# A change to a kernel

A Trainium2 kernel in Tile. Each change is traced through the code before it is run; then its result is given, and at the end why.

## The inputs

From the reference program:

~~~python
kernel_name = 'mk_seq_postln_d1_jaxref_r4_00c25b'
~~~

The reference program's inputs, by name, type and shape:

~~~text
L0_attn_hidden_states: float32 [8, 1024, 256]
L0_attn_Wq: float32 [256, 256]
L0_attn_bq: float32 [256]
L0_attn_Wk: float32 [256, 256]
L0_attn_bk: float32 [256]
L0_attn_Wv: float32 [256, 256]
L0_attn_bv: float32 [256]
L0_attn_Wo: float32 [256, 256]
L0_attn_bo: float32 [256]
L0_attn_gru_const: float32 [1, 16, 1, 1]
L0_attn_gru_W: float32 [8, 16]
L0_attn_gru_b: float32 [8]
L0_attn_rel_embed: float32 [80, 16]
L0_ffn_Wr: float32 [8, 256]
L0_ffn_W1: float32 [8, 256, 1024]
L0_ffn_b1: float32 [8, 1024]
L0_ffn_W2: float32 [8, 1024, 256]
L0_ffn_b2: float32 [8, 256]
L0_ffn_fw1: float32 [256, 1024]
L0_ffn_fb1: float32 [1024]
L0_ffn_fw2: float32 [1024, 256]
L0_ffn_fb2: float32 [256]
~~~

## The kernel

This version passes the check below.

~~~python
import math
from contextlib import ExitStack
import numpy as np
import concourse.bass as bass
import concourse.tile as tile
from concourse import mybir
from concourse.masks import make_identity
from concourse._compat import with_exitstack
F32 = mybir.dt.float32
BF16 = mybir.dt.bfloat16
I32 = mybir.dt.int32
AF = mybir.ActivationFunctionType
ALU = mybir.AluOpType
AX = mybir.AxisListType
PSUM = bass.MemoryType.PSUM
DRAM = bass.MemoryType.DRAM
P = 128
H, D = 16, 16
NG, HG = 4, 4
E = H * D
NE, TOP_K = 8, 2
FF = 1024
NBUCKET, MAX_DIST = 80, 200
CH = 512
NEAR = 2
EDGE = (NEAR + 1) * P - 1
STRIP = 2 * EDGE + 2
WIN = (2 * NEAR + 1) * P
FAR_ROW, SHIFT_ROW = D, D + 8
EPS = 1e-5
def bucket_of(rel):
    rel = np.asarray(rel, np.int32)
    nb = NBUCKET // 2
    exact = nb // 2
    dist = np.abs(rel)
    large = np.log(np.maximum(dist, 1).astype(np.float32) / np.float32(exact))
    large = large / np.float32(math.log(MAX_DIST / exact)) * np.float32(nb - exact)
    large = np.minimum((np.float32(exact) + large).astype(np.int32), nb - 1)
    return (rel > 0) * nb + np.where(dist < exact, dist, large)
def capacity(tokens):
    return max(int(1.25 * (tokens * TOP_K / NE)), 4)
def fallback_rows(tokens):
    return max(-(-(tokens - capacity(tokens)) // P) * P, P)
@with_exitstack
def tile_attention_moe(
    ctx: ExitStack,
    tc: tile.TileContext,
    x: bass.AP,
    wq: bass.AP,
    wk: bass.AP,
    wv: bass.AP,
    wo: bass.AP,
    bq: bass.AP,
    kcl: bass.AP,
    kcr: bass.AP,
    bv: bass.AP,
    gru_w: bass.AP,
    gru_b: bass.AP,
    gru_c: bass.AP,
    rel: bass.AP,
    wr: bass.AP,
    w1: bass.AP,
    b1: bass.AP,
    w2: bass.AP,
    b2: bass.AP,
    fw1: bass.AP,
    fw2: bass.AP,
    fb2: bass.AP,
    out: bass.AP,
):
    nc = tc.nc
    B, N, _ = x.shape
    T = B * N
    NI = N // P
    NCH = N // CH
    IPC = CH // P
    NK = E // P
    NF = FF // P
    CAP = capacity(T)
    assert CAP % P == 0 and N % CH == 0
    FB0 = NE * CAP
    ROWS = FB0 + fallback_rows(T)
    NT = T // P
    keep = ctx.enter_context(tc.tile_pool(name="keep", bufs=1))
    dram = ctx.enter_context(tc.tile_pool(name="dram", bufs=1, space=DRAM))
    x1d = dram.tile([T, E], F32, name="x1d")
    xd = dram.tile([ROWS, E], F32, name="xd")
    yd = dram.tile([ROWS, E], F32, name="yd")
    ident = keep.tile([P, P], F32, name="ident")
    make_identity(nc, ident)
    slot_i = [keep.tile([P, NT], I32, name=f"slot_i{k}") for k in range(TOP_K)]
    wgt = [keep.tile([P, NT], F32, name=f"wgt{k}") for k in range(TOP_K)]
    n_fell = keep.tile([P, 1], I32, name="n_fell")
    neghalf = keep.tile([P, NI], F32, name="neghalf")
    nc.vector.memset(neghalf, -0.5)
    def layernorm(ypool, ys, outs, tag):
        n = len(ys)
        mv = ypool.tile([P, n, 2], F32, tag=f"mv{tag}", name="mv")
        for t, y in enumerate(ys):
            st = ypool.tile([P, 6], F32, tag=f"st{tag}", name="st")
            nc.vector.bn_stats(st, y)
            nc.vector.bn_aggr(mv[:, t, :], st)
        rstd = ypool.tile([P, n], F32, tag=f"rstd{tag}", name="rstd")
        nc.vector.tensor_scalar(rstd, mv[:, :, 1], EPS, None, ALU.add)
        rs = ypool.tile([P, n], F32, tag=f"rs{tag}", name="rs")
        nc.gpsimd.tensor_tensor(rs, rstd, neghalf[:, :n], ALU.pow)
        for t, (y, o) in enumerate(zip(ys, outs)):
            nc.vector.tensor_scalar(
                o, y, mv[:, t, 0:1], rs[:, t : t + 1], ALU.subtract, ALU.mult
            )
    with ExitStack() as at:
        cst = at.enter_context(tc.tile_pool(name="cst", bufs=1))
        perb = at.enter_context(tc.tile_pool(name="perb", bufs=2))
        once = at.enter_context(tc.tile_pool(name="once", bufs=1))
        work = at.enter_context(tc.tile_pool(name="work", bufs=2))
        rt = at.enter_context(tc.tile_pool(name="rt", bufs=1))
        ps_s = at.enter_context(tc.tile_pool(name="ps_s", bufs=2, space=PSUM))
        ps_1 = at.enter_context(tc.tile_pool(name="ps_1", bufs=3, space=PSUM))
        ps_o = at.enter_context(tc.tile_pool(name="ps_o", bufs=1, space=PSUM))
        def bank(name):
            return ps_1.tile([P, CH], F32, tag="bank", name=name)
        def load_x(b):
            xt = perb.tile([P, NI, E], F32, tag="xt", name=f"xt{b}")
            nc.sync.dma_start(out=xt, in_=x[b].rearrange("(t p) e -> p t e", p=P))
            return xt
        xt_first = load_x(0)
        wq_sb = cst.tile([P, NK, NG * P], F32, name="wq_sb")
        wk_sb = cst.tile([P, NK, NG * P], F32, name="wk_sb")
        wv_sb = cst.tile([P, NK, E], F32, name="wv_sb")
        wo_sb = cst.tile([P, NG, E], F32, name="wo_sb")
        wr_sb = cst.tile([P, NK, NE], F32, name="wr_sb")
        for sb, src in ((wq_sb, wq), (wk_sb, wk), (wv_sb, wv), (wo_sb, wo), (wr_sb, wr)):
            nc.sync.dma_start(out=sb, in_=src.rearrange("(k p) m -> p k m", p=P))
        bq_sb = cst.tile([P, NG], F32, name="bq_sb")
        nc.sync.dma_start(out=bq_sb, in_=bq)
        kcl_sb = cst.tile([9, NG * P], F32, name="kcl_sb")
        nc.sync.dma_start(out=kcl_sb, in_=kcl)
        kcr_sb = cst.tile([9, N], F32, name="kcr_sb")
        nc.sync.dma_start(out=kcr_sb, in_=kcr)
        bv_sb = cst.tile([P, E], F32, name="bv_sb")
        nc.sync.dma_start(out=bv_sb, in_=bv.to_broadcast([P, E]))
        gc_sb = cst.tile([P, H], F32, name="gc_sb")
        nc.sync.dma_start(out=gc_sb, in_=gru_c.to_broadcast([P, H]))
        gb_ld = cst.tile([P, 2, 4], F32, name="gb_ld")
        nc.sync.dma_start(
            out=gb_ld.rearrange("p g o -> p (g o)"), in_=gru_b.to_broadcast([P, 8])
        )
        gw_ld = cst.tile([P, 2, 4], F32, name="gw_ld")
        nc.sync.dma_start(out=gw_ld.rearrange("p g o -> p (g o)"), in_=gru_w)
        scale = 1.0 / math.sqrt(D)
        nc.vector.tensor_scalar(wq_sb, wq_sb, scale, None, ALU.mult)
        nc.vector.tensor_scalar(bq_sb, bq_sb, scale, None, ALU.mult)
        gs = cst.tile([P, 2], F32, name="gs")
        nc.vector.tensor_reduce(gs, gw_ld, AX.X, ALU.add)
        gb = cst.tile([P, 2], F32, name="gb")
        nc.vector.tensor_reduce(gb, gb_ld, AX.X, ALU.add)
        wg = cst.tile([P, NK, H, 2], F32, name="wg")
        nc.vector.tensor_copy(
            wg.rearrange("p k h g -> p (k h) g"),
            gs.unsqueeze(1).to_broadcast([P, NK * H, 2]),
        )
        for base, sign in ((0, 1), (D - 1, -1)):
            nc.gpsimd.affine_select(
                out=wg, in_=wg, compare_op=ALU.is_ge, fill=0.0, base=base,
                pattern=[[sign * P, NK], [-sign * D, H], [0, 2]], channel_multiplier=sign,
            )
        anti = cst.tile([P, P], F32, name="anti")
        nc.gpsimd.memset(anti, 0.0)
        nc.gpsimd.affine_select(
            out=anti, in_=anti, compare_op=ALU.not_equal, fill=1.0, base=-(P - 1),
            pattern=[[1, P]], channel_multiplier=1,
        )
        ones = cst.tile([P, P], F32, name="ones")
        nc.gpsimd.memset(ones, 1.0)
        later = cst.tile([P, P], F32, name="later")
        nc.gpsimd.memset(later, -1.0)
        nc.gpsimd.affine_select(
            out=later, in_=later, compare_op=ALU.is_gt, fill=0.0, base=0,
            pattern=[[-1, P]], channel_multiplier=1,
        )
        sel = cst.tile([P, HG, 32], F32, name="sel")
        nc.gpsimd.memset(sel, 0.0)
        nc.gpsimd.affine_select(
            out=sel, in_=sel, compare_op=ALU.not_equal, fill=1.0, base=-D,
            pattern=[[-32, HG], [0, 32]], channel_multiplier=1,
        )
        rank = cst.tile([P, NE], F32, name="rank")
        nc.gpsimd.iota(
            rank, pattern=[[-1, NE]], base=NE, channel_multiplier=0,
            allow_small_or_imprecise_dtypes=True,
        )
        stripd = dram.tile([H, STRIP], F32, name="stripd")
        bias = cst.tile([P, H, WIN], F32, name="bias")
        emb = work.tile([NBUCKET, H], F32, tag="osb", name="emb")
        nc.sync.dma_start(out=emb, in_=rel)
        pe = bank("pe")
        nc.tensor.transpose(pe[:H, :NBUCKET], emb, ident[:NBUCKET, :NBUCKET])
        embT = work.tile([H, NBUCKET], F32, tag="qT", name="embT")
        nc.vector.tensor_copy(embT, pe[:H, :NBUCKET])
        strip = work.tile([H, STRIP], F32, tag="kT", name="strip")
        buckets = bucket_of(np.arange(STRIP) - EDGE)
        cuts = [0, *(np.flatnonzero(np.diff(buckets)) + 1), STRIP]
        for lo, hi in zip(cuts[:-1], cuts[1:]):
            bk = int(buckets[lo])
            nc.vector.tensor_copy(
                strip[:, int(lo) : int(hi)],
                embT[:, bk : bk + 1].to_broadcast([H, int(hi - lo)]),
            )
        nc.sync.dma_start(out=stripd, in_=strip)
        sd = stripd[:, :]
        nc.sync.dma_start(
            out=bias,
            in_=bass.AP(sd.tensor, sd.offset, [[1, P], [STRIP, H], [1, WIN]]),
        )
        far = bucket_of(np.arange(NEAR * P + 1, N))
        farn = bucket_of(-np.arange(NEAR * P + 1, N))
        assert len(set(far)) == 1 and len(set(farn)) == 1
        cfar = cst.tile([P, 2, H], F32, name="cfar")
        for s, bk in enumerate((int(farn[0]), int(far[0]))):
            nc.sync.dma_start(out=cfar[:, s, :], in_=rel[bk : bk + 1, :].to_broadcast([P, H]))
        farw = cst.tile([P, NI, H, NI], F32, name="farw")
        nc.gpsimd.memset(farw, 0.0)
        for i in range(NI):
            for s, (lo, hi) in enumerate(((0, i - NEAR), (i + NEAR + 1, NI))):
                if hi > lo:
                    nc.gpsimd.tensor_copy(
                        farw[:, i, :, lo:hi],
                        cfar[:, s, :].unsqueeze(2).to_broadcast([P, H, hi - lo]),
                    )
        a_rows = [cst.tile([P, IPC, HG, 32], F32, name=f"a_rows{i}") for i in range(2)]
        m_rows = [cst.tile([P, IPC, HG, 32], F32, name=f"m_rows{i}") for i in range(2)]
        for t in (*a_rows, *m_rows):
            nc.gpsimd.memset(t, 0.0)
        incl = [cst.tile([P, NE + 1, NI], F32, name=f"incl{i}") for i in range(2)]
        o_acc = ps_o.tile([P, CH], F32, name="o_acc")
        nc.vector.memset(o_acc, 0.0)
        zero = work.tile([P, 1, E], F32, tag="osb", name="zero")
        nc.gpsimd.memset(zero, 0.0)
        for rows in (xd, yd[FB0:ROWS, :]):
            per = rows.shape[0] // P
            spread = rows.rearrange("(p n) e -> p n e", p=P)
            for lo in range(0, per, 32):
                n = min(32, per - lo)
                nc.sync.dma_start(
                    out=spread[:, lo : lo + n, :], in_=zero.to_broadcast([P, n, E])
                )
        def prologue(b, xt):
            xT = once.tile([P, NK, N], F32, tag="xT", name=f"xT{b}")
            for k in range(NK):
                for c in range(NCH):
                    pt = bank("pt")
                    for i in range(IPC):
                        nc.tensor.transpose(
                            pt[:, i * P : (i + 1) * P],
                            xt[:, c * IPC + i, k * P : (k + 1) * P],
                            ident,
                        )
                    nc.scalar.copy(xT[:, k, c * CH : (c + 1) * CH], pt)
            pg = bank("pg")
            pgv = pg[:, : NI * 2 * H].rearrange("p (t m) -> p t m", t=NI)
            for t in range(NI):
                for k in range(NK):
                    nc.tensor.matmul(
                        pgv[:, t, :],
                        xT[:, k, t * P : (t + 1) * P],
                        wg[:, k].rearrange("p h g -> p (h g)"),
                        start=(k == 0),
                        stop=(k == NK - 1),
                    )
            z = work.tile([P, NI * H, 2], F32, tag="qT", name="z")
            nc.vector.tensor_tensor(
                z,
                pg[:, : NI * 2 * H].rearrange("p (m g) -> p m g", g=2),
                gb.unsqueeze(1).to_broadcast([P, NI * H, 2]),
                ALU.add,
            )
            nc.scalar.activation(z, z, AF.Tanh, scale=0.5)
            nc.vector.tensor_scalar(z, z, 0.5, 0.5, ALU.mult, ALU.add)
            g = rt.tile([P, NI, H], F32, tag="g", name="g", bufs=2)
            nc.vector.tensor_tensor(
                g,
                z[:, :, 1].rearrange("p (t h) -> p t h", t=NI),
                gc_sb.unsqueeze(1).to_broadcast([P, NI, H]),
                ALU.mult,
            )
            gf = g.rearrange("p t h -> p (t h)")
            nc.vector.scalar_tensor_tensor(gf, gf, 1.0, z[:, :, 0], ALU.subtract, ALU.mult)
            nc.vector.tensor_scalar(gf, gf, 2.0, None, ALU.add)
            pr = bank("pr")
            nc.tensor.matmul(pr[:, : NI * H], anti, gf, start=True, stop=True)
            grev = rt.tile([P, NI, H], F32, tag="grev", name="grev", bufs=2)
            nc.vector.tensor_copy(grev.rearrange("p t h -> p (t h)"), pr[:, : NI * H])
            v = perb.tile([P, NI, H, D + 1], F32, tag="v", name=f"v{b}")
            nc.gpsimd.memset(v[:, :, :, D : D + 1], 1.0)
            for j in range(0, NI, 2):
                pv = bank("pv")
                pvv = pv.rearrange("p (j e) -> p j e", j=2)
                for jj in range(2):
                    for k in range(NK):
                        nc.tensor.matmul(
                            pvv[:, jj, :],
                            xT[:, k, (j + jj) * P : (j + jj + 1) * P],
                            wv_sb[:, k, :],
                            start=(k == 0),
                            stop=(k == NK - 1),
                        )
                for jj in range(2):
                    nc.vector.tensor_tensor(
                        v[:, j + jj, :, 0:D],
                        pvv[:, jj, :].rearrange("p (h d) -> p h d", h=H),
                        bv_sb.rearrange("p (h d) -> p h d", h=H),
                        ALU.add,
                    )
            return xT, g, grev, v
        def attend(b, xT, g, grev, v):
            oT = once.tile([P, NG, N], F32, tag="oT", name=f"oT{b}")
            for hg in range(NG):
                hs = slice(hg * HG, (hg + 1) * HG)
                cols = slice(hg * P, (hg + 1) * P)
                kT = work.tile([P, N], F32, tag="kT", name=f"kT{b}_{hg}")
                for c in range(NCH):
                    cs = slice(c * CH, (c + 1) * CH)
                    pk = bank("pk")
                    for k in range(NK):
                        nc.tensor.matmul(
                            pk, wk_sb[:, k, cols], xT[:, k, cs], start=(k == 0), stop=False
                        )
                    nc.tensor.matmul(
                        pk, kcl_sb[:, cols], kcr_sb[:, cs], start=False, stop=True
                    )
                    nc.scalar.copy(kT[:, cs], pk)
                kb = work.tile([P, N], BF16, tag="kb", name=f"kb{b}_{hg}")
                nc.gpsimd.tensor_copy(kb, kT)
                biasb = work.tile([P, HG, WIN], BF16, tag="biasb", name=f"biasb{b}_{hg}")
                nc.gpsimd.tensor_copy(biasb, bias[:, hs, :])
                for c in range(NCH):
                    cs = slice(c * CH, (c + 1) * CH)
                    n = (b * NG + hg) * NCH + c
                    is_ = slice(c * IPC, (c + 1) * IPC)
                    dg = work.tile([P, IPC, HG, P], F32, tag="dg", name=f"dg{n}")
                    nc.gpsimd.tensor_tensor(
                        dg,
                        anti.unsqueeze(1).unsqueeze(1).to_broadcast([P, IPC, HG, P]),
                        grev[:, is_, hs].unsqueeze(3).to_broadcast([P, IPC, HG, P]),
                        ALU.mult,
                    )
                    dgb = work.tile([P, IPC, HG, P], BF16, tag="dgb", name=f"dgb{n}")
                    nc.gpsimd.tensor_copy(dgb, dg)
                    ar = a_rows[n % 2]
                    nc.vector.tensor_tensor(
                        ar[:, :, :, FAR_ROW : FAR_ROW + NI],
                        farw[:, is_, hs, :],
                        g[:, is_, hs].unsqueeze(3).to_broadcast([P, IPC, HG, NI]),
                        ALU.mult,
                    )
                    pq = bank("pq")
                    for k in range(NK):
                        nc.tensor.matmul(
                            pq, wq_sb[:, k, cols], xT[:, k, cs], start=(k == 0), stop=False
                        )
                    for i in range(IPC):
                        nc.tensor.matmul(
                            pq[:, i * P : (i + 1) * P],
                            ar[:, i].rearrange("p h m -> p (h m)"),
                            ident,
                            start=False,
                            stop=(i == IPC - 1),
                        )
                    qT = work.tile([P, CH], F32, tag="qT", name=f"qT{n}")
                    nc.scalar.activation(
                        qT, pq, AF.Identity, bias=bq_sb[:, hg : hg + 1], scale=1.0
                    )
                    qb = work.tile([P, CH], BF16, tag="qb", name=f"qb{n}")
                    nc.gpsimd.tensor_copy(qb, qT)
                    mh = work.tile([P, IPC, HG, NCH], F32, tag="mh", name=f"mh{n}")
                    for i in range(IPC):
                        qi = c * IPC + i
                        for hh in range(HG):
                            rows = slice(hh * 32, (hh + 1) * 32)
                            for kc in range(NCH):
                                lo = max(qi - NEAR, kc * IPC)
                                hi = min(qi + NEAR + 1, (kc + 1) * IPC)
                                pm = bank("pm")
                                nc.tensor.matmul(
                                    pm,
                                    qb[rows, i * P : (i + 1) * P],
                                    kb[rows, kc * CH : (kc + 1) * CH],
                                    start=True,
                                    stop=(hi <= lo),
                                )
                                if hi > lo:
                                    nc.tensor.matmul(
                                        pm[:, (lo - kc * IPC) * P : (hi - kc * IPC) * P],
                                        dgb[:, i, hh, :],
                                        biasb[
                                            :, hh,
                                            (lo - qi + NEAR) * P : (hi - qi + NEAR) * P,
                                        ],
                                        start=False,
                                        stop=True,
                                    )
                                nc.vector.tensor_reduce(
                                    mh[:, i, hh, kc : kc + 1], pm, AX.X, ALU.max
                                )
                    mr = m_rows[n % 2]
                    nc.vector.tensor_reduce(
                        mr[:, :, :, SHIFT_ROW], mh, AX.X, ALU.max, negate=True
                    )
                    pmr = bank("pmr")
                    for i in range(IPC):
                        nc.tensor.matmul(
                            pmr[:, i * P : (i + 1) * P],
                            mr[:, i].rearrange("p h m -> p (h m)"),
                            ident,
                            start=True,
                            stop=True,
                        )
                    nc.vector.tensor_tensor(qT, qT, pmr, ALU.add)
                    for j in range(NI):
                        lo = max(j - NEAR, c * IPC)
                        hi = min(j + NEAR + 1, (c + 1) * IPC)
                        for h0 in range(0, HG, 2):
                            sc = ps_s.tile([P, 2, CH], F32, tag="sc", name=f"sc{n}_{j}")
                            for hh in range(h0, h0 + 2):
                                rows = slice(hh * 32, (hh + 1) * 32)
                                nc.tensor.matmul(
                                    sc[:, hh - h0, :],
                                    kT[rows, j * P : (j + 1) * P],
                                    qT[rows, :],
                                    start=True,
                                    stop=(hi <= lo),
                                )
                            for hh in range(h0, h0 + 2):
                                for i in range(lo, hi):
                                    ii = i - c * IPC
                                    d = j - i + NEAR
                                    nc.tensor.matmul(
                                        sc[:, hh - h0, ii * P : (ii + 1) * P],
                                        bias[:, hg * HG + hh, d * P : (d + 1) * P],
                                        dg[:, ii, hh, :],
                                        start=False,
                                        stop=(i == hi - 1),
                                    )
                            pr_ = work.tile(
                                [P, 2, CH], F32, tag="pr", name=f"pr{n}_{j}"
                            )
                            nc.scalar.activation(pr_, sc, AF.Exp)
                            for hh in range(h0, h0 + 2):
                                nc.tensor.matmul(
                                    o_acc[hh * 32 : hh * 32 + D + 1, :],
                                    v[:, j, hg * HG + hh, :],
                                    pr_[:, hh - h0, :],
                                    start=(j == 0),
                                    stop=(j == NI - 1),
                                )
                    osb = work.tile([P, CH], F32, tag="osb", name=f"osb{n}")
                    nc.scalar.copy(osb, o_acc)
                    pb = bank("pb")
                    nc.tensor.matmul(
                        pb, sel.rearrange("p h m -> p (h m)"), osb, start=True, stop=True
                    )
                    rec = work.tile([P, CH], F32, tag="rec", name=f"rec{n}", bufs=1)
                    nc.vector.reciprocal(rec, pb)
                    nc.vector.tensor_tensor(oT[:, hg, cs], osb, rec, ALU.mult)
            return oT
        def epilogue(b, xt, oT):
            for t in range(NI):
                po = bank("po")
                for hg in range(NG):
                    nc.tensor.matmul(
                        po[:, :E],
                        oT[:, hg, t * P : (t + 1) * P],
                        wo_sb[:, hg, :],
                        start=(hg == 0),
                        stop=(hg == NG - 1),
                    )
                nc.vector.tensor_tensor(xt[:, t, :], xt[:, t, :], po[:, :E], ALU.add)
            rows = [xt[:, t, :] for t in range(NI)]
            layernorm(rt, rows, rows, "a")
            nc.sync.dma_start(
                out=x1d[b * N : (b + 1) * N, :].rearrange("(t p) e -> p t e", p=P), in_=xt
            )
            pl = ps_1.tile([P, NI, NE], F32, tag="bank", name="pl")
            for t in range(NI):
                px = bank("px")
                for k in range(NK):
                    nc.tensor.transpose(
                        px[:, k * P : (k + 1) * P], xt[:, t, k * P : (k + 1) * P], ident
                    )
                x1T = work.tile([P, NK, P], F32, tag="x1T", name=f"x1T{b}_{t}")
                nc.vector.tensor_copy(x1T.rearrange("p k t -> p (k t)"), px[:, : NK * P])
                for k in range(NK):
                    nc.tensor.matmul(
                        pl[:, t, :], x1T[:, k, :], wr_sb[:, k, :],
                        start=(k == 0), stop=(k == NK - 1),
                    )
            def small(tag, *shape):
                return rt.tile([P, *shape], F32, tag=tag, name=f"{tag}{b}")
            def over_e(a):
                return a.unsqueeze(2).to_broadcast([P, NI, NE])
            rank_b = rank.unsqueeze(1).to_broadcast([P, NI, NE])
            pp = small("pp", NI, NE)
            mx = small("mx", NI)
            nc.vector.tensor_reduce(mx, pl, AX.X, ALU.max)
            nc.vector.tensor_tensor(pp, pl, over_e(mx), ALU.subtract)
            nc.scalar.activation(pp, pp, AF.Exp)
            nc.vector.tensor_reduce(mx, pp, AX.X, ALU.add)
            nc.vector.reciprocal(mx, mx)
            nc.vector.tensor_tensor(pp, pp, over_e(mx), ALU.mult)
            oh, top = [], []
            for k in range(TOP_K):
                m = small(f"top{k}", NI)
                nc.vector.tensor_reduce(m, pp, AX.X, ALU.max)
                o = small(f"oh{k}", NI, NE)
                nc.vector.tensor_tensor(o, pp, over_e(m), ALU.is_equal)
                nc.vector.tensor_tensor(o, o, rank_b, ALU.mult)
                first = small(f"first{k}", NI)
                nc.vector.tensor_reduce(first, o, AX.X, ALU.max)
                nc.vector.tensor_tensor(o, rank_b, over_e(first), ALU.is_equal)
                if k + 1 < TOP_K:
                    nc.vector.scalar_tensor_tensor(pp, o, -2.0, pp, ALU.mult, ALU.add)
                oh.append(o)
                top.append(m)
            both = small("both", NI)
            nc.vector.tensor_tensor(both, top[0], top[1], ALU.add)
            nc.vector.tensor_scalar(both, both, 1e-9, None, ALU.max)
            nc.vector.reciprocal(both, both)
            match = small("match", NE, NI)
            nc.vector.tensor_tensor(
                match, oh[0].rearrange("p t e -> p e t"), oh[1].rearrange("p t e -> p e t"),
                ALU.add,
            )
            stay = small("stay", NI)
            nc.vector.memset(stay, 1.0)
            place = small("place", NI, NE)
            now, before = incl[b % 2], incl[(b + 1) % 2]
            def count(e, who):
                nc.vector.tensor_tensor_scan(
                    now[:, e, :], ones[:, :NI], who,
                    before[:, e, NI - 1 : NI] if b else 0.0,
                    ALU.mult, ALU.add,
                )
                pc = bank("pc")[:, :NI]
                nc.tensor.matmul(pc, ones, now[:, e, :], start=True, stop=False)
                nc.tensor.matmul(pc, later, who, start=False, stop=True)
                return pc
            for e in range(NE):
                who = small("who", NI)
                nc.vector.tensor_tensor(who, match[:, e, :], stay, ALU.mult)
                pc = count(e, who)
                nc.vector.tensor_scalar(
                    place[:, :, e], pc, float(e * CAP - 1), None, ALU.add
                )
                spill = small("spill", NI)
                nc.vector.scalar_tensor_tensor(
                    spill, pc, float(CAP), who, ALU.is_gt, ALU.mult
                )
                nc.vector.tensor_tensor(stay, stay, spill, ALU.subtract)
            fell = small("fell", NI)
            nc.vector.tensor_scalar(fell, stay, -1.0, 1.0, ALU.mult, ALU.add)
            pc = count(NE, fell)
            if b == B - 1:
                pf = bank("pf")[:, :1]
                nc.tensor.matmul(pf, ones, now[:, NE, NI - 1 : NI], start=True, stop=True)
                nc.vector.tensor_copy(n_fell, pf)
            fbrow = small("fbrow", NI)
            nc.vector.tensor_scalar(fbrow, pc, float(FB0 - 1), None, ALU.add)
            ts = slice(b * NI, (b + 1) * NI)
            for k in range(TOP_K):
                nc.vector.tensor_tensor(oh[k], oh[k], place, ALU.mult)
                s = small(f"s{k}", NI)
                nc.vector.tensor_reduce(s, oh[k], AX.X, ALU.add)
                diff = small(f"diff{k}", NI)
                nc.vector.tensor_tensor(diff, fbrow, s, ALU.subtract)
                nc.vector.tensor_tensor(diff, diff, fell, ALU.mult)
                nc.vector.tensor_tensor(s, s, diff, ALU.add)
                nc.vector.tensor_copy(slot_i[k][:, ts], s)
                nc.vector.tensor_tensor(top[k], top[k], both, ALU.mult)
                nc.vector.tensor_tensor(wgt[k][:, ts], top[k], stay, ALU.mult)
            nc.vector.tensor_tensor(wgt[0][:, ts], wgt[0][:, ts], fell, ALU.add)
            for t in range(NI):
                col = b * NI + t
                for k in range(TOP_K):
                    nc.gpsimd.indirect_dma_start(
                        out=xd[:, :],
                        out_offset=bass.IndirectOffsetOnAxis(
                            ap=slot_i[k][:, col : col + 1], axis=0
                        ),
                        in_=xt[:, t, :],
                        in_offset=None,
                    )
        xt = xt_first
        ready = prologue(0, xt)
        for b in range(B):
            following = load_x(b + 1) if b + 1 < B else None
            oT = attend(b, *ready)
            if following is not None:
                ready = prologue(b + 1, following)
            epilogue(b, xt, oT)
            xt = following
    with ExitStack() as ex:
        wpool = ex.enter_context(tc.tile_pool(name="wpool", bufs=2))
        tok = ex.enter_context(tc.tile_pool(name="tok", bufs=3))
        hid = ex.enter_context(tc.tile_pool(name="hid", bufs=2))
        ps_t = ex.enter_context(tc.tile_pool(name="ps_t", bufs=2, space=PSUM))
        ps_h = ex.enter_context(tc.tile_pool(name="ps_h", bufs=4, space=PSUM))
        ps_y = ex.enter_context(tc.tile_pool(name="ps_y", bufs=2, space=PSUM))
        b1_sb = wpool.tile([P, NE + 1, NF], F32, name="b1_sb", bufs=1)
        nc.sync.dma_start(out=b1_sb, in_=b1)
        def chunk(e, row, size, w1_sb, w2_sb, b2_sb):
            n = size // P
            xs = tok.tile([P, IPC, E], F32, tag="xs", name=f"xs{row}")
            nc.sync.dma_start(
                out=xs[:, :n, :],
                in_=xd[row : row + size, :].rearrange("(t p) e -> p t e", p=P),
            )
            xsT = hid.tile([P, NK, CH], F32, tag="xsT", name=f"xsT{row}")
            for k in range(NK):
                pt = ps_t.tile([P, CH], F32, tag="pt", name=f"pt{row}_{k}")
                for t in range(n):
                    nc.tensor.transpose(
                        pt[:, t * P : (t + 1) * P], xs[:, t, k * P : (k + 1) * P], ident
                    )
                nc.vector.tensor_copy(xsT[:, k, :size], pt[:, :size])
            hT = hid.tile([P, NF, CH], F32, tag="hT", name=f"hT{row}")
            for f in range(NF):
                ph = ps_h.tile([P, CH], F32, tag="ph", name=f"ph{row}_{f}")
                for k in range(NK):
                    nc.tensor.matmul(
                        ph[:, :size],
                        w1_sb[:, k, f * P : (f + 1) * P],
                        xsT[:, k, :size],
                        start=(k == 0),
                        stop=(k == NK - 1),
                    )
                nc.scalar.activation(
                    hT[:, f, :size], ph[:, :size], AF.Gelu, bias=b1_sb[:, e, f : f + 1],
                    scale=1.0,
                )
            ys = tok.tile([P, IPC, E], F32, tag="ys", name=f"ys{row}")
            for t in range(n):
                py = ps_y.tile([P, E], F32, tag="py", name=f"py{row}_{t}")
                for f in range(NF):
                    nc.tensor.matmul(
                        py,
                        hT[:, f, t * P : (t + 1) * P],
                        w2_sb[:, f, :],
                        start=(f == 0),
                        stop=(f == NF - 1),
                    )
                nc.vector.tensor_tensor(ys[:, t, :], py, b2_sb, ALU.add)
            nc.sync.dma_start(
                out=yd[row : row + size, :].rearrange("(t p) e -> p t e", p=P),
                in_=ys[:, :n, :],
            )
        def weights(e, s1, s2, sb):
            w1_sb = wpool.tile([P, NK, FF], F32, tag="w1", name=f"w1_{e}")
            w2_sb = wpool.tile([P, NF, E], F32, tag="w2", name=f"w2_{e}")
            b2_sb = wpool.tile([P, E], F32, tag="b2", name=f"b2_{e}")
            nc.scalar.dma_start(out=w1_sb, in_=s1.rearrange("(k p) f -> p k f", p=P))
            nc.scalar.dma_start(out=w2_sb, in_=s2.rearrange("(f p) e -> p f e", p=P))
            nc.scalar.dma_start(out=b2_sb, in_=sb.to_broadcast([P, E]))
            return w1_sb, w2_sb, b2_sb
        for e in range(NE):
            ws = weights(e, w1[e], w2[e], b2[e : e + 1, :])
            for row in range(e * CAP, (e + 1) * CAP, CH):
                chunk(e, row, min(CH, (e + 1) * CAP - row), *ws)
        fell_n = nc.values_load(n_fell[0:1, 0:1])
        with tc.If(fell_n > 0):
            ws = weights(NE, fw1, fw2, fb2)
            for row in range(FB0, ROWS, CH):
                if row == FB0:
                    chunk(NE, row, min(CH, ROWS - row), *ws)
                else:
                    with tc.If(fell_n > row - FB0):
                        chunk(NE, row, min(CH, ROWS - row), *ws)
    with ExitStack() as fi:
        big = fi.enter_context(tc.tile_pool(name="big", bufs=3))
        sm = fi.enter_context(tc.tile_pool(name="sm", bufs=4))
        of = out.rearrange("b n e -> (b n) e")
        for b in range(B):
            res = big.tile([P, NI, E], F32, tag="res", name=f"res{b}")
            rs_ = slice(b * N, (b + 1) * N)
            nc.sync.dma_start(out=res, in_=x1d[rs_, :].rearrange("(t p) e -> p t e", p=P))
            for t in range(NI):
                col = b * NI + t
                for k in range(TOP_K):
                    gy = sm.tile([P, E], F32, tag=f"gy{k}", name=f"gy{k}_{col}")
                    nc.gpsimd.indirect_dma_start(
                        out=gy,
                        out_offset=None,
                        in_=yd[:, :],
                        in_offset=bass.IndirectOffsetOnAxis(
                            ap=slot_i[k][:, col : col + 1], axis=0
                        ),
                    )
                    nc.vector.scalar_tensor_tensor(
                        res[:, t, :], gy, wgt[k][:, col : col + 1], res[:, t, :],
                        ALU.mult, ALU.add,
                    )
            rows = [res[:, t, :] for t in range(NI)]
            layernorm(sm, rows, rows, "f")
            nc.sync.dma_start(out=of[rs_, :].rearrange("(t p) e -> p t e", p=P), in_=res)
def laid_out(inputs):
    i = {k.split("_", 2)[2] if k.startswith("L0_") else k: np.asarray(v) for k, v in inputs.items()}
    def padded(wT):
        w = np.zeros((E, H, 32), wT.dtype)
        w[:, :, :D] = wT.reshape(E, H, D)
        return w.reshape(E, H * 32)
    n = i["hidden_states"].shape[1]
    bq = np.zeros((NG, HG, 32), i["bq"].dtype)
    bq[:, :, :D] = i["bq"].reshape(NG, HG, D)
    wo = np.zeros((H, 32, E), i["Wo"].dtype)
    wo[:, :D] = i["Wo"].T.reshape(H, D, E)
    wo[0, D] = i["bo"]
    kcl = np.zeros((9, H, 32), i["bk"].dtype)
    kcr = np.zeros((9, n), i["bk"].dtype)
    for r in range(n // P):
        kcl[r, :, FAR_ROW + r] = 1
        kcr[r, r * P : (r + 1) * P] = 1
    kcl[8, :, :D] = i["bk"].reshape(H, D)
    kcl[8, :, SHIFT_ROW] = 1
    kcr[8] = 1
    b1 = np.concatenate([i["b1"], i["fb1"][None]]).reshape(NE + 1, FF // P, P)
    laid = {
        "x": i["hidden_states"],
        "wq": padded(i["Wq"].T),
        "wk": padded(i["Wk"].T),
        "wv": i["Wv"].T,
        "wo": wo.reshape(H * 32, E),
        "bq": bq.reshape(NG, P).T,
        "kcl": kcl.reshape(9, H * 32),
        "kcr": kcr,
        "bv": i["bv"][None],
        "gru_w": np.tile(i["gru_W"].T, (P // D, 1)),
        "gru_b": i["gru_b"][None],
        "gru_c": i["gru_const"].reshape(1, H),
        "rel": i["rel_embed"],
        "wr": i["Wr"].T,
        "w1": i["W1"],
        "b1": b1.transpose(2, 0, 1),
        "w2": i["W2"],
        "b2": i["b2"],
        "fw1": i["fw1"],
        "fw2": i["fw2"],
        "fb2": i["fb2"][None],
    }
    return {f"in_{k}_dram": np.ascontiguousarray(v) for k, v in laid.items()}
def kernel(**inputs):
    import concourse.bacc as _bacc
    import concourse.tile as _tile
    from concourse.bass_utils import run_bass_kernel_spmd as _run
    nc = _bacc.Bacc("TRN2", target_bir_lowering=False, num_devices=1)
    arrays = laid_out(inputs)
    args = [
        nc.dram_tensor(name, a.shape, mybir.dt.from_np(a.dtype), kind="ExternalInput").ap()
        for name, a in arrays.items()
    ]
    shape = arrays["in_x_dram"].shape
    args.append(nc.dram_tensor("out_0_dram", shape, F32, kind="ExternalOutput").ap())
    with _tile.TileContext(nc) as tc:
        tile_attention_moe(tc, *args)
    r = _run(nc, [arrays], core_ids=[0])
    return r.results[0]["out_0_dram"]
~~~

## The check

Each version is built for the chip and then run in the instruction-level simulator with its race detector on. The run must end, and the outputs must be finite and agree with the reference within bounds. A version can fail by a data race, a semaphore race, a deadlock, NaN or inf, wrong values, a read of memory that it has not written, or a refusal by the build. The simulator fills memory that was never written with NaN and refuses most reads of bytes that still belong to an earlier tile. Tile gives a tile its slot at its first write; tiles of one tag take their slots in the order in which the code first writes them, while other ready work may be reordered; a deadlock over slots is found when the kernel is built. The race detector takes semaphore waits and drains, with what follows from them, as order. Queue order serves between TensorE's matmuls and transposes, except in the row-tile case below; on another engine it does not order a compute instruction's write after an earlier compute instruction's read, whatever the distance. It also counts as data races, when nothing orders them, two engines on one PSUM bank and 32-partition quadrant, reads included; two matmuls from different row tiles of one tiling mode into one bank and quadrant; and two Pool instructions in which different Q7 cores both read or both write the same 16 partitions, the cores being counted from each operand's start partition. A wait on an engine's compute instruction covers its earlier compute instructions. Most reads of SBUF or PSUM bytes last written under another tensor's name are refused, padding included.

## Change 1, to the kernel above

~~~diff
--- before.py
+++ after.py
@@ -28,6 +28,10 @@
 WIN = (2 * NEAR + 1) * P
 FAR_ROW, SHIFT_ROW = D, D + 8
 EPS = 1e-5
+META = 8
+M_TOK, M_PL, M_W = E, E + 1, E + 3
+FAR_AWAY = 1 << 20
+FULL, GRAN = 3, 256
 def bucket_of(rel):
     rel = np.asarray(rel, np.int32)
     nb = NBUCKET // 2
@@ -83,14 +87,12 @@
     NT = T // P
     keep = ctx.enter_context(tc.tile_pool(name="keep", bufs=1))
     dram = ctx.enter_context(tc.tile_pool(name="dram", bufs=1, space=DRAM))
-    x1d = dram.tile([T, E], F32, name="x1d")
-    xd = dram.tile([ROWS, E], F32, name="xd")
-    yd = dram.tile([ROWS, E], F32, name="yd")
+    xd = dram.tile([ROWS, E + META], F32, name="xd")
+    yd = dram.tile([FB0 + 1, E], F32, name="yd")
     ident = keep.tile([P, P], F32, name="ident")
     make_identity(nc, ident)
     slot_i = [keep.tile([P, NT], I32, name=f"slot_i{k}") for k in range(TOP_K)]
-    wgt = [keep.tile([P, NT], F32, name=f"wgt{k}") for k in range(TOP_K)]
-    n_fell = keep.tile([P, 1], I32, name="n_fell")
+    counts = keep.tile([P, NE + 1], I32, name="counts")
     neghalf = keep.tile([P, NI], F32, name="neghalf")
     nc.vector.memset(neghalf, -0.5)
     def layernorm(ypool, ys, outs, tag):
@@ -120,8 +122,10 @@
         def bank(name):
             return ps_1.tile([P, CH], F32, tag="bank", name=name)
         def load_x(b):
-            xt = perb.tile([P, NI, E], F32, tag="xt", name=f"xt{b}")
-            nc.sync.dma_start(out=xt, in_=x[b].rearrange("(t p) e -> p t e", p=P))
+            xt = perb.tile([P, NI, E + META], F32, tag="xt", name=f"xt{b}")
+            nc.sync.dma_start(
+                out=xt[:, :, :E], in_=x[b].rearrange("(t p) e -> p t e", p=P)
+            )
             return xt
         xt_first = load_x(0)
         wq_sb = cst.tile([P, NK, NG * P], F32, name="wq_sb")
@@ -234,16 +238,21 @@
         incl = [cst.tile([P, NE + 1, NI], F32, name=f"incl{i}") for i in range(2)]
         o_acc = ps_o.tile([P, CH], F32, name="o_acc")
         nc.vector.memset(o_acc, 0.0)
-        zero = work.tile([P, 1, E], F32, tag="osb", name="zero")
+        zero = work.tile([P, 1, E + META], F32, tag="osb", name="zero")
         nc.gpsimd.memset(zero, 0.0)
-        for rows in (xd, yd[FB0:ROWS, :]):
-            per = rows.shape[0] // P
-            spread = rows.rearrange("(p n) e -> p n e", p=P)
-            for lo in range(0, per, 32):
-                n = min(32, per - lo)
-                nc.sync.dma_start(
-                    out=spread[:, lo : lo + n, :], in_=zero.to_broadcast([P, n, E])
-                )
+        per = ROWS // P
+        spread = xd[:, :].rearrange("(p n) e -> p n e", p=P)
+        for lo in range(0, per, 32):
+            n = min(32, per - lo)
+            nc.sync.dma_start(
+                out=spread[:, lo : lo + n, :], in_=zero.to_broadcast([P, n, E + META])
+            )
+        nc.sync.dma_start(out=yd[0:1, :], in_=zero[0:1, 0, :E])
+        number = cst.tile([P, NI], F32, name="number")
+        nc.gpsimd.iota(
+            number, pattern=[[P, NI]], base=FAR_AWAY, channel_multiplier=1,
+            allow_small_or_imprecise_dtypes=True,
+        )
         def prologue(b, xt):
             xT = once.tile([P, NK, N], F32, tag="xT", name=f"xT{b}")
             for k in range(NK):
@@ -474,12 +483,9 @@
                         start=(hg == 0),
                         stop=(hg == NG - 1),
                     )
-                nc.vector.tensor_tensor(xt[:, t, :], xt[:, t, :], po[:, :E], ALU.add)
-            rows = [xt[:, t, :] for t in range(NI)]
+                nc.vector.tensor_tensor(xt[:, t, :E], xt[:, t, :E], po[:, :E], ALU.add)
+            rows = [xt[:, t, :E] for t in range(NI)]
             layernorm(rt, rows, rows, "a")
-            nc.sync.dma_start(
-                out=x1d[b * N : (b + 1) * N, :].rearrange("(t p) e -> p t e", p=P), in_=xt
-            )
             pl = ps_1.tile([P, NI, NE], F32, tag="bank", name="pl")
             for t in range(NI):
                 px = bank("px")
@@ -560,9 +566,9 @@
             nc.vector.tensor_scalar(fell, stay, -1.0, 1.0, ALU.mult, ALU.add)
             pc = count(NE, fell)
             if b == B - 1:
-                pf = bank("pf")[:, :1]
-                nc.tensor.matmul(pf, ones, now[:, NE, NI - 1 : NI], start=True, stop=True)
-                nc.vector.tensor_copy(n_fell, pf)
+                pf = bank("pf")[:, : NE + 1]
+                nc.tensor.matmul(pf, ones, now[:, :, NI - 1], start=True, stop=True)
+                nc.vector.tensor_copy(counts, pf)
             fbrow = small("fbrow", NI)
             nc.vector.tensor_scalar(fbrow, pc, float(FB0 - 1), None, ALU.add)
             ts = slice(b * NI, (b + 1) * NI)
@@ -575,9 +581,13 @@
                 nc.vector.tensor_tensor(diff, diff, fell, ALU.mult)
                 nc.vector.tensor_tensor(s, s, diff, ALU.add)
                 nc.vector.tensor_copy(slot_i[k][:, ts], s)
+                nc.vector.tensor_scalar(xt[:, :, M_PL + k], s, 1.0, None, ALU.add)
                 nc.vector.tensor_tensor(top[k], top[k], both, ALU.mult)
-                nc.vector.tensor_tensor(wgt[k][:, ts], top[k], stay, ALU.mult)
-            nc.vector.tensor_tensor(wgt[0][:, ts], wgt[0][:, ts], fell, ALU.add)
+                nc.vector.tensor_tensor(xt[:, :, M_W + k], top[k], stay, ALU.mult)
+            nc.vector.tensor_tensor(xt[:, :, M_W], xt[:, :, M_W], fell, ALU.add)
+            nc.vector.tensor_scalar(
+                xt[:, :, M_TOK], number, float(b * N), None, ALU.add
+            )
             for t in range(NI):
                 col = b * NI + t
                 for k in range(TOP_K):
@@ -602,14 +612,21 @@
         wpool = ex.enter_context(tc.tile_pool(name="wpool", bufs=2))
         tok = ex.enter_context(tc.tile_pool(name="tok", bufs=3))
         hid = ex.enter_context(tc.tile_pool(name="hid", bufs=2))
+        sm = ex.enter_context(tc.tile_pool(name="sm", bufs=3))
         ps_t = ex.enter_context(tc.tile_pool(name="ps_t", bufs=2, space=PSUM))
         ps_h = ex.enter_context(tc.tile_pool(name="ps_h", bufs=4, space=PSUM))
         ps_y = ex.enter_context(tc.tile_pool(name="ps_y", bufs=2, space=PSUM))
         b1_sb = wpool.tile([P, NE + 1, NF], F32, name="b1_sb", bufs=1)
         nc.sync.dma_start(out=b1_sb, in_=b1)
+        place1 = wpool.tile([P, IPC], F32, name="place1", bufs=1)
+        nc.gpsimd.iota(
+            place1, pattern=[[P, IPC]], base=1, channel_multiplier=1,
+            allow_small_or_imprecise_dtypes=True,
+        )
+        of = out.rearrange("b n e -> (b n) e")
         def chunk(e, row, size, w1_sb, w2_sb, b2_sb):
             n = size // P
-            xs = tok.tile([P, IPC, E], F32, tag="xs", name=f"xs{row}")
+            xs = tok.tile([P, IPC, E + META], F32, tag="xs", name=f"xs{row}")
             nc.sync.dma_start(
                 out=xs[:, :n, :],
                 in_=xd[row : row + size, :].rearrange("(t p) e -> p t e", p=P),
@@ -622,6 +639,58 @@
                         pt[:, t * P : (t + 1) * P], xs[:, t, k * P : (k + 1) * P], ident
                     )
                 nc.vector.tensor_copy(xsT[:, k, :size], pt[:, :size])
+            def small(tag, dt=F32):
+                return sm.tile([P, IPC], dt, tag=tag, name=f"{tag}{row}")[:, :n]
+            ends = []
+            for k in range(TOP_K):
+                end = small(f"end{k}")
+                nc.vector.scalar_tensor_tensor(
+                    end, xs[:, :n, M_PL + k], float(row), place1[:, :n],
+                    ALU.subtract, ALU.is_equal,
+                )
+                if e < NE:
+                    nc.vector.scalar_tensor_tensor(
+                        end, xs[:, :n, M_PL + 1 - k], float(e * CAP), end,
+                        ALU.is_le, ALU.mult,
+                    )
+                ends.append(end)
+            end = ends[0]
+            if e < NE:
+                end = small("end")
+                nc.vector.tensor_tensor(end, ends[0], ends[1], ALU.add)
+            dst = small("dst")
+            nc.vector.scalar_tensor_tensor(
+                dst, end, -float(FAR_AWAY), xs[:, :n, M_TOK], ALU.mult, ALU.add
+            )
+            nc.vector.scalar_tensor_tensor(
+                dst, dst, 0.0, dst, ALU.is_equal, ALU.add
+            ) if False else None
+            dst_i = small("dst_i", I32)
+            nc.vector.tensor_copy(dst_i, dst)
+            if e < NE:
+                def pick(tag, a, b_):
+                    t0, t1 = small(tag), small(tag + "t")
+                    nc.vector.tensor_tensor(t0, ends[0], a, ALU.mult)
+                    nc.vector.tensor_tensor(t1, ends[1], b_, ALU.mult)
+                    nc.vector.tensor_tensor(t0, t0, t1, ALU.add)
+                    return t0
+                oth = pick("oth", xs[:, :n, M_PL + 1], xs[:, :n, M_PL])
+                oth_i = small("oth_i", I32)
+                nc.vector.tensor_copy(oth_i, oth)
+                w_oth = pick("w_oth", xs[:, :n, M_W + 1], xs[:, :n, M_W])
+                w_own = pick("w_own", xs[:, :n, M_W], xs[:, :n, M_W + 1])
+                for t in range(n):
+                    gy = sm.tile([P, E], F32, tag="gy", name=f"gy{row}_{t}", bufs=4)
+                    nc.gpsimd.indirect_dma_start(
+                        out=gy,
+                        out_offset=None,
+                        in_=yd[:, :],
+                        in_offset=bass.IndirectOffsetOnAxis(ap=oth_i[:, t : t + 1], axis=0),
+                    )
+                    nc.vector.scalar_tensor_tensor(
+                        xs[:, t, :E], gy, w_oth[:, t : t + 1], xs[:, t, :E],
+                        ALU.mult, ALU.add,
+                    )
             hT = hid.tile([P, NF, CH], F32, tag="hT", name=f"hT{row}")
             for f in range(NF):
                 ph = ps_h.tile([P, CH], F32, tag="ph", name=f"ph{row}_{f}")
@@ -649,10 +718,30 @@
                         stop=(f == NF - 1),
                     )
                 nc.vector.tensor_tensor(ys[:, t, :], py, b2_sb, ALU.add)
-            nc.sync.dma_start(
-                out=yd[row : row + size, :].rearrange("(t p) e -> p t e", p=P),
-                in_=ys[:, :n, :],
-            )
+                if e < NE:
+                    nc.vector.scalar_tensor_tensor(
+                        xs[:, t, :E], ys[:, t, :], w_own[:, t : t + 1], xs[:, t, :E],
+                        ALU.mult, ALU.add,
+                    )
+                else:
+                    nc.vector.tensor_tensor(xs[:, t, :E], ys[:, t, :], xs[:, t, :E], ALU.add)
+            if e < NE - 1:
+                nc.sync.dma_start(
+                    out=yd[row + 1 : row + 1 + size, :].rearrange("(t p) e -> p t e", p=P),
+                    in_=ys[:, :n, :],
+                )
+            rows = [xs[:, t, :E] for t in range(n)]
+            ends_ = [ys[:, t, :] for t in range(n)]
+            layernorm(sm, rows, ends_, "f")
+            for t in range(n):
+                nc.gpsimd.indirect_dma_start(
+                    out=of,
+                    out_offset=bass.IndirectOffsetOnAxis(ap=dst_i[:, t : t + 1], axis=0),
+                    in_=ys[:, t, :],
+                    in_offset=None,
+                    bounds_check=T - 1,
+                    oob_is_err=False,
+                )
         def weights(e, s1, s2, sb):
             w1_sb = wpool.tile([P, NK, FF], F32, tag="w1", name=f"w1_{e}")
             w2_sb = wpool.tile([P, NF, E], F32, tag="w2", name=f"w2_{e}")
@@ -661,46 +750,24 @@
             nc.scalar.dma_start(out=w2_sb, in_=s2.rearrange("(f p) e -> p f e", p=P))
             nc.scalar.dma_start(out=b2_sb, in_=sb.to_broadcast([P, E]))
             return w1_sb, w2_sb, b2_sb
-        for e in range(NE):
-            ws = weights(e, w1[e], w2[e], b2[e : e + 1, :])
-            for row in range(e * CAP, (e + 1) * CAP, CH):
-                chunk(e, row, min(CH, (e + 1) * CAP - row), *ws)
-        fell_n = nc.values_load(n_fell[0:1, 0:1])
-        with tc.If(fell_n > 0):
-            ws = weights(NE, fw1, fw2, fb2)
-            for row in range(FB0, ROWS, CH):
-                if row == FB0:
-                    chunk(NE, row, min(CH, ROWS - row), *ws)
-                else:
-                    with tc.If(fell_n > row - FB0):
-                        chunk(NE, row, min(CH, ROWS - row), *ws)
-    with ExitStack() as fi:
-        big = fi.enter_context(tc.tile_pool(name="big", bufs=3))
-        sm = fi.enter_context(tc.tile_pool(name="sm", bufs=4))
-        of = out.rearrange("b n e -> (b n) e")
-        for b in range(B):
-            res = big.tile([P, NI, E], F32, tag="res", name=f"res{b}")
-            rs_ = slice(b * N, (b + 1) * N)
-            nc.sync.dma_start(out=res, in_=x1d[rs_, :].rearrange("(t p) e -> p t e", p=P))
-            for t in range(NI):
-                col = b * NI + t
-                for k in range(TOP_K):
-                    gy = sm.tile([P, E], F32, tag=f"gy{k}", name=f"gy{k}_{col}")
-                    nc.gpsimd.indirect_dma_start(
-                        out=gy,
-                        out_offset=None,
-                        in_=yd[:, :],
-                        in_offset=bass.IndirectOffsetOnAxis(
-                            ap=slot_i[k][:, col : col + 1], axis=0
-                        ),
-                    )
-                    nc.vector.scalar_tensor_tensor(
-                        res[:, t, :], gy, wgt[k][:, col : col + 1], res[:, t, :],
-                        ALU.mult, ALU.add,
-                    )
-            rows = [res[:, t, :] for t in range(NI)]
-            layernorm(sm, rows, rows, "f")
-            nc.sync.dma_start(out=of[rs_, :].rearrange("(t p) e -> p t e", p=P), in_=res)
+        def expert_weights(e):
+            if e < NE:
+                return weights(e, w1[e], w2[e], b2[e : e + 1, :])
+            return weights(NE, fw1, fw2, fb2)
+        ws = expert_weights(0)
+        for e in range(NE + 1):
+            count = nc.values_load(counts[0:1, e : e + 1])
+            lo, hi = (e * CAP, (e + 1) * CAP) if e < NE else (FB0, ROWS)
+            row, ahead = lo, None
+            while row < hi:
+                big = row - lo < FULL * CH if e < NE else row > lo
+                size = min(CH if big else GRAN, hi - row)
+                with tc.If(count > row - lo):
+                    chunk(e, row, size, *ws)
+                row += size
+                if ahead is None and e < NE:
+                    ahead = expert_weights(e + 1)
+            ws = ahead
 def laid_out(inputs):
     i = {k.split("_", 2)[2] if k.startswith("L0_") else k: np.asarray(v) for k, v in inputs.items()}
     def padded(wT):
~~~

### Trace

**Step 1. Inventory in diff order.**
- Constants: META=8, M_TOK=256, M_PL=257, M_W=259, FAR_AWAY=2^20, FULL=3, GRAN=256.
- DRAM: `x1d` goes. `xd` becomes [ROWS, 264] and `yd` [FB0+1, 256]. `wgt` and `n_fell` go, and `counts` [P, 9] I32 comes.
- `load_x`: tag "xt" grows to [P, NI, 264], and the DMA fills `xt[:, :, :E]`.
- Init: `zero` is [P, 1, 264]. `xd` is zeroed whole, and of `yd` only row 0. `number` iota is added.
- Epilogue: views become `:E`, and the `x1d` store is gone.
- `counts` comes from `now[:, :, NI - 1]` in a PSUM "bank".
- Metadata writes go into `xt` columns M_PL+k, M_W+k, M_TOK. The scatter line is untouched.
- Expert phase: pool `sm`, `place1`, `of`, and `xs` with 264 columns.
- `chunk`: end flags, `dst_i`, gather from `yd`, weighted sums, layernorm "f", scatter to `of` with a bounds check.
- Driver: one `tc.If(count > row - lo)` per chunk, with the next weights fetched ahead. The final combine phase is gone.

**Step 2. Space.** "xt" grows by 8·8·4·2 = 512 B per partition with NI=8 (`kcr` has eight block rows plus one). `zero` takes 1056 B in the 2048 B slot of "osb". Expert phase: weights about 34 KiB, `tok` 3·(4224+4096) B = 24,960 B, `hid` 2·(4+16) KiB = 40 KiB, `sm` a few KiB. PSUM there is still 2+4+2 = 8 banks. Space is no concern.

**Step 3. Counts.** Are all columns of `now` written before the `pf` matmul? `count(e, who)` writes `now[:, e, :]` for e=0..7, and `count(NE, fell)` writes column 8. The moving operand is [128, 9]. Multiplying by all ones sums the last inclusive counts, as the old `n_fell` did for one column. `tensor_copy(counts, pf)` converts to int32 on VectorE, which may read PSUM. Closed.

**Step 4. Who writes the 264 columns of `xt`?**
- `load_x`: 0..255.
- `xt[:, :, M_PL + k]`, k=0,1: 257 and 258.
- `xt[:, :, M_W + k]`, k=0,1: 259 and 260. The `fell` addition touches 259 again.
- `xt[:, :, M_TOK]`: 256.

That makes 261 columns. Columns 261, 262 and 263 have no writer, and there is no memset on `xt`. Does anything read them? The scatter still has `in_=xt[:, t, :]`, the full row of 264, and its destination `xd[:, :]` is also 264 wide. So for b=0, t=0, k=0 the Pool DMA reads 12 never-written bytes per partition. It repeats at t=7 and for later b: a reused slot was also never written in those columns. The zeroing of `xd` does not help, because the source is `xt`, and the scatter overwrites the destination zeros. Memory never written holds NaN, and such a read is itself a failure. No schedule avoids it, since no instruction anywhere fills the columns.

**Step 5. End flags.** For k=0 in expert e: `(M_PL - row) == place1`, with place1 = p+128t+1 and M_PL = slot+1, holds exactly for the row's own slot. The second factor, other place+1 <= e·CAP, holds when the other slot is in an earlier expert. So one of a token's two rows ends it. Float values stay below 2^24. Sound for routed rows.

**Step 6. Unused rows of a chunk.** With count 1000 and a chunk covering 512..1023, rows 1000..1023 keep the zeros of `xd`. Their M_TOK is 0, without FAR_AWAY. M_PL=0 gives 0-row, never equal to place1≥1, so end=0. Then dst = 0·(-2^20)+0 = 0. Is index 0 dropped by `bounds_check=T - 1`? No, 0 is in range. The statement that might have addressed it sits under `if False else None` and issues nothing. Each padded row therefore writes its layernorm result into `of` row 0. Its sum is 0 plus gy·0 plus ys·0 (`w_oth` and `w_own` are zero), so the layernorm gives 0. Row 0 is also repeated within one DMA; the Trainium skill, on DMA, says destination indices must be unique within an indirect scatter and that one writer's data remains. Padded chunks of experts after token 0's final expert leave output row 0 at zeros, so token 0 is wrong for nearly any routing.

**Step 7. Gather from `yd`.** Row 0 is written from `zero[0:1, 0, :E]`. Ended rows use the other place+1, written by `yd[row + 1 : row + 1 + size, :]` in an earlier expert whose count exceeded that offset. Other rows use index 0. Indexed rows are therefore written, though most of `yd` is not when the source AP `yd[:, :]` is first named. Whether the simulator inspects the whole source is not shown. Expert 7's rows are never stored and never indexed, as no expert comes after it.

**Step 8. Fallback rows.** Fallen tokens have both places at FB0+r. At e=NE, `ends[0]` alone matches, the weight is 1, and `xs + ys` matches the old result of wgt[0]=1, wgt[1]=0. Padding there hits row 0 too.

**Step 9. Weights and slots.** `ws` for e is in use when `expert_weights(e + 1)` fills the second slot after the first chunk; e+2 is first written only after all chunks of e have been issued in code. Two slots suffice, with no cycle. `layernorm` writes `ys` after the `yd` store reads it; Tile derives that dependency, and those between scatters to `of`.

**Step 10. Weighing.** Two faults stand. The scatter of never-written columns 261..263 occurs in the first epilogue on every schedule, ahead of any expert work. The zeros landing on output row 0 would give wrong values later, if the run got that far. NaN is the other possible face of the first fault, but its nature is an unwritten read. The forecast is a failure at the `xd` scatter, by a read of unwritten SBUF.

Verdict before the run: it reads memory that it has not written, or goes out of bounds (chance of passing: 5 in 100).

### Result

The version read memory that it had not written, or went out of bounds.

~~~text
RuntimeError: Attempt to read data for sbuf tensor xt0_96 (id: 11) accessed memory that's partially uninitialized
~~~

## Trying a fix

Step 4 holds: `xt0_96` is batch 0's `xt`, partially uninitialized in columns 261 to 263. A repair must write them before each scatter. Step 6's row-0 writes need `FAR_AWAY` in unused rows; step 7's open question on unwritten `yd` rows is settled by zeroing them.

~~~diff
--- before.py
+++ after.py
@@ -241,4 +241,5 @@
         zero = work.tile([P, 1, E + META], F32, tag="osb", name="zero")
         nc.gpsimd.memset(zero, 0.0)
+        nc.gpsimd.memset(zero[:, :, M_TOK : M_TOK + 1], float(FAR_AWAY))
         per = ROWS // P
         spread = xd[:, :].rearrange("(p n) e -> p n e", p=P)
@@ -249,4 +250,12 @@
             )
         nc.sync.dma_start(out=yd[0:1, :], in_=zero[0:1, 0, :E])
+        per = FB0 // P
+        spread = yd[1 : FB0 + 1, :].rearrange("(p n) e -> p n e", p=P)
+        for lo in range(0, per, 32):
+            n = min(32, per - lo)
+            nc.sync.dma_start(
+                out=spread[:, lo : lo + n, :],
+                in_=zero[:, :, :E].to_broadcast([P, n, E]),
+            )
         number = cst.tile([P, NI], F32, name="number")
         nc.gpsimd.iota(
@@ -586,4 +595,5 @@
                 nc.vector.tensor_tensor(xt[:, :, M_W + k], top[k], stay, ALU.mult)
             nc.vector.tensor_tensor(xt[:, :, M_W], xt[:, :, M_W], fell, ALU.add)
+            nc.vector.memset(xt[:, :, M_W + TOP_K :], 0.0)
             nc.vector.tensor_scalar(
                 xt[:, :, M_TOK], number, float(b * N), None, ALU.add
~~~

All 264 columns of every `xt` are now written before its scatter. An unused or abandoned row of `xd` carries index 1048576, above `T - 1`, so it is dropped and output row 0 survives. Every row of `yd` has a value before a gather names it. No tile grows. What remains untried is the expert phase under nine counts: conditional chunks, Pool DMAs inside them and the order of scatters into `of`. A pass is more likely than not. Chance of passing: 72 in 100.

The patched version passed the check.

The pass confirms the three hunks together: the read in the message is gone, and it is cured, since the columns now hold zeros. No hunk was tested alone, and the patched version was not run on a chip. "A repair must write them" is too strict: by the code, `META = 5` would also leave no column without a writer. "settled by zeroing them" should read avoided: whether unwritten `yd` rows matter stays open. The price is clearing `FB0` more rows, which later `yd` stores must follow. The statement under `if False else None` remains dead.

## Why change 1 failed

The check's rule decides: most reads of memory that has not been written are refused, this scatter's source row included, whether or not the value is used later. Before the change `xt` was exactly `E` wide and its load filled it, so a whole-row source was safe.

By the code, a chip would not be harmed by this read: the stale words go to `xd` and back into `xs`, where no line uses them. None of this was run on a chip.

The trace in hindsight. The trace's forecast was right, and step 4 decided it. Recounted, the 512 B growth, 1056 B, 24,960 B, 34 KiB and 40 KiB hold. Step 6's second fault holds by the code, but the failing run did not reach it. The patched version puts `FAR_AWAY` into the `M_TOK` column of `zero`, so rows of `xd` that no token fills are dropped by `bounds_check=T - 1`, while ending rows still give their token number. Step 8 is wrong that `ends[0]` alone matches: a fallen token has the same place in both columns, so both flags match, and the code uses only `ends[0]` at `e == NE`. Its conclusion stands.

To carry over. When a tile row is widened to carry metadata and a whole-row DMA moves it, count the written columns against the full width of the source; clearing the destination does not initialise the source.
